# A change to a kernel

A Trainium2 kernel in Tile. Each change is traced through the code before it is run; then its result is given, and at the end why.

## The inputs

From the reference program:

~~~python
kernel_name = 'mk_gps_d2_gnn_r32_2c89e6'
~~~

The reference program's inputs, by name, type and shape:

~~~text
x: float32 [3125, 256]
src: int32 [53125]
dst: int32 [53125]
edge_type_64: int32 [53125]
edge_weight: float32 [53125]
L0_gnn_W: float32 [256, 256]
L0_gnn_b: float32 [256]
L0_mix_W_qkv: float32 [256, 768]
L0_mix_b_qkv: float32 [768]
L0_mix_W_out: float32 [256, 256]
L0_mix_b_out: float32 [256]
L0_ffn_router_w: float32 [32, 256]
L0_ffn_router_b: float32 [32]
L0_ffn_W1: float32 [32, 256, 64]
L0_ffn_b1: float32 [32, 64]
L0_ffn_W2: float32 [32, 64, 256]
L0_ffn_b2: float32 [32, 256]
L1_gnn_query_emb: float32 [256]
L1_gnn_Wq: float32 [256, 256]
L1_gnn_bq: float32 [256]
L1_gnn_Wk: float32 [256, 256]
L1_gnn_bk: float32 [256]
L1_gnn_Wv: float32 [256, 256]
L1_gnn_bv: float32 [256]
L1_gnn_rel_w: float32 [64, 64]
L1_gnn_Wo: float32 [256, 256]
L1_gnn_bo: float32 [256]
L1_gnn_gamma: float32 [256]
L1_gnn_beta: float32 [256]
L1_mix_W_qkv: float32 [256, 384]
L1_mix_W_out: float32 [128, 256]
L1_mix_b_out: float32 [256]
L1_ffn_W_gat: float32 [256, 16]
L1_ffn_att_src: float32 [4, 4]
L1_ffn_att_dst: float32 [4, 4]
L1_ffn_b_gat: float32 [16]
L1_ffn_ln_gamma: float32 [16]
L1_ffn_ln_beta: float32 [16]
L1_ffn_W1: float32 [4, 256, 512]
L1_ffn_b1: float32 [4, 512]
L1_ffn_W2: float32 [4, 512, 256]
L1_ffn_b2: float32 [4, 256]
L1_ffn_edge_index: int32 [2, 32768]
~~~

## The kernel

This version passes the check below. Parts that the changes do not touch are left out, as marked.

~~~python
import math
from contextlib import ExitStack
import numpy as np
import concourse.bacc as bacc
import concourse.bass as bass
import concourse.tile as tile
from concourse import mybir
from concourse.bass_utils import run_bass_kernel_spmd
from concourse.masks import make_identity
F32 = mybir.dt.float32
BF16 = mybir.dt.bfloat16
I32 = mybir.dt.int32
AF = mybir.ActivationFunctionType
OP = mybir.AluOpType
# ... lines 15 to 17 left out
P = 128
N = 3125
D = 256
KB = D // P
NT = 25
NP = NT * P
LAST = N - (NT - 1) * P
E = 53125
CB = 16
# ... lines 27 to 32 stand in the diff
BIG = 1e30
RE = 256
NR = C * P // RE
SW = 48
SG = 8
# ... lines 38 to 41 left out
GS = 40
COLS = [(a, min(512, NP - a)) for a in range(0, NP, 512)]
def rows(t):
    return P if t < NT - 1 else LAST
def row_bcast(ap, n):
    return bass.AP(tensor=ap.tensor, offset=ap.offset, ap=[[0, n], [1, ap.size()]])
class Net:
    def __init__(self, ctx, tc, ins, out):
        self.tc, self.nc, self.a, self.out = tc, tc.nc, ins, out
        nc = self.nc
        self.const = const = ctx.enter_context(tc.tile_pool(name="const", bufs=1))
        self.dram = ctx.enter_context(tc.tile_pool(name="dram", bufs=1, space=DRAM))
# ... lines 54 to 65 left out
        self.iota = const.tile([P, P], F32, name="iota")
        nc.gpsimd.iota(self.iota, pattern=[[1, P]], base=0, channel_multiplier=0,
                       allow_small_or_imprecise_dtypes=True)
        self.iotap = const.tile([P, 1], F32, name="iotap")
        nc.gpsimd.iota(self.iotap, pattern=[[0, 1]], base=0, channel_multiplier=1,
                       allow_small_or_imprecise_dtypes=True)
        self.before = const.tile([P, P], F32, name="before")
        nc.vector.tensor_scalar(self.before, self.iota, self.iotap, None, op0=OP.is_lt)
        self.ones = const.tile([P, P], F32, name="ones")
        nc.vector.memset(self.ones, 1.0)
        self.eps = const.tile([P, 2], F32, name="eps")
        nc.vector.memset(self.eps[:, 0:1], EPS)
        nc.vector.memset(self.eps[:, 1:2], 1e-7)
# ... lines 79 to 89 left out
    def layernorm(self, work, src, dst, rstd=None):
        nc = self.nc
        st = work.tile([P, 6], F32, name="ln_st")
        mv = work.tile([P, 2], F32, name="ln_mv")
# ... lines 94 to 99 left out
    def transpose_to(self, ps, src, dst):
        nc = self.nc
        pT = ps.tile([P, KB, P], F32, name="pT")
        for k in range(KB):
            nc.tensor.transpose(pT[:, k, :], src[:, k * P:(k + 1) * P], self.ident)
        nc.scalar.copy(dst, pT)
    def mm_rows(self, out, xT, w, bias=None):
        nc = self.nc
        for k in range(KB):
            nc.tensor.matmul(out, xT[:, k, :], w[:, k, :], start=(k == 0),
                             stop=(k == KB - 1 and bias is None))
        if bias is not None:
            nc.tensor.matmul(out, self.ones[0:1, :out.shape[0]], bias, start=False, stop=True)
    def load_kb(self, pool, name, ap, by=None):
        t = pool.tile([P, ap.shape[0] // P, ap.shape[1]], F32, name=name)
        (by or self.nc.scalar).dma_start(t, ap.rearrange("(k p) n -> p k n", p=P))
        return t
# ... lines 117 to 120 left out
    def graph(self):
# ... lines 122 to 130 left out
        self.first = const.tile([P, C], F32, name="first")
# ... lines 132 to 144 left out
        nc.vector.tensor_scalar(first, cnt, 0.0, None, op0=OP.is_equal)
    def layer0(self):
# ... lines 147 to 150 left out
        with ExitStack() as ctx:
            big = ctx.enter_context(tc.tile_pool(name="l0_big", bufs=1))
            work = ctx.enter_context(tc.tile_pool(name="l0_work", bufs=3))
            xT = big.tile([P, KB, NP], F32, name="xT")
            q2T = big.tile([P, KB, NP], F32, name="q2T")
            nq = big.tile([P, NT], F32, name="nq")
            w_y = self.load_kb(big, "w_y", a["gcn_wT"])
            w_kv = self.load_kb(big, "w_kv", a["mix0_wkv"])
            w_q = self.load_kb(big, "w_q", a["mix0_wq"])
            w_vT = self.load_kb(big, "w_vT", a["mix0_wvT"])
            w_o = self.load_kb(big, "w_o", a["mix0_wo"])
            b_qkv = self.load_row(big, "b_qkv", a["mix0_b"])
# ... lines 163 to 167 left out
            with tc.tile_pool(name="l0_ps1", bufs=2, space=PSUM) as ps:
                for t in range(NT):
                    xn = work.tile([P, D], F32, name="xn")
# ... lines 171 to 173 left out
                    py = ps.tile([P, D], F32, name="py")
# ... lines 175 to 179 left out
                for c in range(KB):
                    pw = ps.tile([P, D], F32, name="py")
# ... lines 182 to 185 left out
                pw = ps.tile([P, D], F32, name="py")
                self.mm_rows(pw[0:1], b_v.unsqueeze(2), w_o, b_o)
                nc.scalar.copy(b_vo, pw[0:1])
            with tc.tile_pool(name="l0_ps2", bufs=1, space=PSUM) as ps, \
                    tc.tile_pool(name="l0_acc", bufs=1, space=PSUM) as pacc:
                kvT = [pacc.tile([P, D], F32, name=f"kvT{k}") for k in range(KB)]
                csum = pacc.tile([1, D], F32, name="csum")
                for t in range(NT):
# ... lines 194 to 196 left out
                    pkv = ps.tile([P, 2 * D], F32, name="pkv", bufs=2)
# ... lines 198 to 202 left out
                    st = work.tile([P, 2, 6], F32, name="mx_st")
                    mv = work.tile([P, 2, 2], F32, name="mx_mv")
# ... lines 205 to 208 left out
                    sd = work.tile([P, 3, 2], F32, name="mx_sd")
                    nc.scalar.activation(sd[:, 0, :], mv[:, :, 1], AF.Sqrt, bias=self.eps[:, 1:2],
                                         scale=float(D))
# ... lines 212 to 214 left out
                    q2 = work.tile([P, D], F32, name="q2")
                    k2 = work.tile([P, D], F32, name="k2")
                    v = work.tile([P, D], F32, name="v")
                    sq = work.tile([P, 2, D], F32, name="sq")
                    nc.scalar.activation(q2, pq, AF.Square, bias=sd[:, 2, 0:1], scale=sd[:, 1, 0:1])
                    nc.scalar.activation(k2, pkv[:, 0:D], AF.Square, bias=sd[:, 2, 1:2],
                                         scale=sd[:, 1, 1:2])
# ... lines 222 to 230 left out
                kv = big.tile([P, KB, D], F32, name="kv")
                for k in range(KB):
                    nc.vector.tensor_copy(kv[:, k, :], kvT[k])
                cn = work.tile([1, D], F32, name="cn")
# ... lines 235 to 237 left out
                pc = ps.tile([P, KB], F32, name="pq")
# ... lines 239 to 241 left out
                rc = work.tile([P, KB], F32, name="rc")
                nc.vector.tensor_copy(rc, pc)
                kvo = big.tile([P, KB, D], F32, name="kvo")
                for c in range(KB):
                    pw = ps.tile([P, D], F32, name="pvo")
# ... lines 247 to 257 left out
            with tc.tile_pool(name="l0_edge", bufs=2) as ep, \
# ... lines 259 to 286 left out
                for t in range(NT):
                    for k in range(NTAB):
                        at = ep.tile([P, D], F32, name="at", bufs=6)
                        nc.sync.dma_start(at, agg[k][t * P:(t + 1) * P, :])
                        nc.vector.tensor_add(self.xs[:, t, :], self.xs[:, t, :], at)
    def experts(self):
# ... lines 293 to 295 left out
        with ExitStack() as ctx:
# ... lines 297 to 306 left out
            xT = big.tile([P, KB, NP], F32, name="xT")
# ... lines 308 to 312 left out
            nc.gpsimd.iota(mine.rearrange("p (e h) -> p e h", h=H), pattern=[[1, NE], [0, H]], base=0,
                           channel_multiplier=-1, allow_small_or_imprecise_dtypes=True)
# ... lines 315 to 319 left out
                    xn = work.tile([P, D], F32, name="xn")
# ... lines 321 to 415 left out
    def look_up(self, pool, ps, table, width, hi, ohr, out, g, n=4):
# ... lines 417 to 424 left out
    def layer1(self):
# ... lines 426 to 430 left out
        with ExitStack() as octx:
            keep = octx.enter_context(tc.tile_pool(name="l1_keep", bufs=1))
# ... lines 433 to 437 left out
            with ExitStack() as ctx:
# ... lines 439 to 455 left out
                xT = big.tile([P, KB, NP], F32, name="xT")
# ... lines 457 to 483 left out
                with tc.tile_pool(name="l1_ps2", bufs=2, space=PSUM) as ps, \
                        tc.tile_pool(name="l1_acc", bufs=1, space=PSUM) as pacc:
# ... lines 486 to 622 left out
    def routed(self):
# ... lines 624 to 627 left out
        with ExitStack() as octx:
            keep = octx.enter_context(tc.tile_pool(name="rt_keep", bufs=1))
            xT = keep.tile([P, KB, NP], F32, name="xT")
# ... lines 631 to 639 left out
            with ExitStack() as ctx:
# ... lines 641 to 648 left out
                first = big.tile([P, C2], F32, name="first")
# ... lines 650 to 657 left out
                with tc.tile_pool(name="rt_ps1", bufs=2, space=PSUM) as ps:
                    for t in range(NT):
                        xn = work.tile([P, D], F32, name="xn")
# ... lines 661 to 706 left out
                with tc.tile_pool(name="rt_edge2", bufs=1) as ep, \
                        tc.tile_pool(name="rt_ps3", bufs=3, space=PSUM) as ps, \
                        tc.tile_pool(name="rt_acc", bufs=1, space=PSUM) as pacc:
# ... lines 710 to 749 left out
                nc.scalar.activation(s[:, :, 2], s[:, :, 1], AF.Sqrt, bias=self.eps[:, 0:1],
                                     scale=1.0 / 16)
# ... lines 752 to 780 left out
            with tc.tile_pool(name="rt_h", bufs=2) as hp, \
                    tc.tile_pool(name="rt_ps4", bufs=3, space=PSUM) as ps:
                for n0, w in COLS:
                    for e in range(NE):
                        h = hp.tile([P, M, 512], F32, name="h")
                        for m in range(M):
# ... lines 787 to 790 left out
                            nc.scalar.activation(h[:, m, :w], ph[:, :w], AF.Gelu, bias=b1[:, e, m:m + 1])
                        for j in range(w // P):
# ... lines 793 to 797 left out
                            nc.tensor.matmul(po, self.ones[0:1, :], b2[:, e * D:(e + 1) * D],
# ... lines 799 to 801 left out
    def finish(self):
        nc = self.nc
        for t in range(NT):
            r = rows(t)
            nc.sync.dma_start(self.out[t * P:t * P + r, :], self.xs[:r, t, :])
class Fast(Net):
# ... lines 808 to 819 left out
    def load_terms(self, pool, work, name, ap):
        return self.terms(pool, name, self.load_row(work, name + "_f", ap, 3))
    def mm_rows(self, out, xT, w, bias=None):
        if bias is None or bias.shape[0] == 1:
            Net.mm_rows(self, out, xT, w, bias)
            return
        nc = self.nc
        for k in range(KB):
            nc.tensor.matmul(out, xT[:, k, :], w[:, k, :], start=(k == 0), stop=False)
        nc.tensor.matmul(out, self.ones3[:, :out.shape[0]], bias, start=False, stop=True)
    def prepare(self, ctx):
        tc, nc, a = self.tc, self.nc, self.a
        keep = ctx.enter_context(tc.tile_pool(name="pr_keep", bufs=1, reuse_waits="tile"))
        self.xtab = self.dram.tile([NP, D], F32, name="xtab")
        self.pid = keep.tile([P, NT], I32, name="pid")
        self.win = keep.tile([P, NT], I32, name="win")
        self.offs = keep.tile([P, 3, NT], I32, name="offs")
        self.deg = keep.tile([P, NT], F32, name="deg")
        self.deg1 = keep.tile([P, NT], F32, name="deg1")
        self.none = keep.tile([P, NT], I32, name="none")
# ... lines 840 to 845 stand in the diff
        for k in range(2):
            nc.vector.tensor_scalar(self.later[:, k:k + 1], self.iotap[:3], float(k), -1.0, op0=OP.is_gt,
                                    op1=OP.mult)
        with ExitStack() as ctx:
            one = ctx.enter_context(tc.tile_pool(name="pr_one", bufs=1, reuse_waits="tile"))
# ... lines 851 to 855 left out
            nc.gpsimd.iota(node, pattern=[[P, NT]], base=0, channel_multiplier=1,
                           allow_small_or_imprecise_dtypes=True)
# ... lines 858 to 863 left out
            for g in range(0, NT, G):
                gs = slice(g, g + G)
                for t in range(g, g + G):
                    scr = work.tile([P, RE], F32, name="scr")
                    nc.vector.scalar_tensor_tensor(scr[:, :NR], fb, node[:, t:t + 1], one256[:, :NR],
                                                   op0=OP.is_lt, op1=OP.mult,
                                                   accum_out=cnt[:, 0, t:t + 1])
                nc.vector.tensor_scalar(row[:, gs], cnt[:, 0, gs], -1.0, 0.0, op0=OP.add, op1=OP.max)
                nc.vector.tensor_copy(rowi[:, gs], row[:, gs])
                for t in range(g, g + G):
# ... lines 874 to 878 left out
                    nc.vector.scalar_tensor_tensor(scr, found, node[:, t:t + 1], one256,
                                                   op0=OP.is_lt, op1=OP.mult,
                                                   accum_out=cnt[:, 1, t:t + 1])
# ... lines 882 to 886 left out
            nc.vector.tensor_copy(parts[:, 0, :NT], self.iota[:, :NT])
            nc.vector.tensor_copy(parts[:, 1, :NT], self.iotap.to_broadcast([P, NT]))
            nc.vector.scalar_tensor_tensor(start, row, float(RE), cnt[:, 1], op0=OP.mult, op1=OP.add)
# ... lines 890 to 894 left out
            nc.vector.tensor_scalar(nexts[:, 0, :], self.iota, 1.0, self.iotap, op0=OP.add,
                                    op1=OP.is_equal)
            nc.vector.tensor_scalar(nexts[:, 1, :], self.iota, float(1 - P), self.iotap, op0=OP.add,
# ... lines 898 to 901 left out
            nc.vector.scalar_tensor_tensor(deg, pn[:, 0], float(RE), start, op0=OP.mult, op1=OP.subtract)
# ... lines 903 to 905 left out
            at = self.ordered(one, ps, deg, parts, self.place)
            nc.vector.scalar_tensor_tensor(self.pid, at[:, 0], float(P), at[:, 1], op0=OP.mult, op1=OP.add)
            sp = one.tile([P, NT], I32, name="sp")
            nc.vector.scalar_tensor_tensor(sp, at[:, 2], float(RE), at[:, 3], op0=OP.mult, op1=OP.add)
# ... lines 910 to 912 left out
            nc.vector.tensor_copy(self.deg, at[:, 4])
            nc.vector.tensor_scalar(self.deg1, self.deg, 1.0, None, op0=OP.max)
            nc.vector.tensor_scalar(self.none, self.deg, 0.0, None, op0=OP.is_equal)
            nc.vector.tensor_scalar(self.pidx, self.pid, float(N - 1), None, op0=OP.min)
            slots = one.tile([P, NT], F32, name="slots")
            for t in range(NT):
                nc.gpsimd.memset(slots[:, t:t + 1], float(SLOTS[t]))
# ... lines 920 to 928 left out
            nc.vector.tensor_tensor(many, self.deg, slots, op=OP.is_gt)
            nc.vector.tensor_reduce(bad[:, 1:2], many, axis=AX.X, op=OP.max)
            pf = ps.tile([1, 2], F32, name="g2a")
            nc.tensor.matmul(pf, self.ones[:, 0:1], bad, start=True, stop=True)
# ... lines 933 to 942 stand in the diff
        NJ, G = parts.shape[1], 5
        kind = one.tile([P, NT], F32, name="kind")
        nc.vector.tensor_scalar(kind, deg, float(NB - 1), -1.0, op0=OP.min, op1=OP.mult)
        nc.vector.tensor_scalar(kind, kind, float(NB - 1), None, op0=OP.add)
        oh = one.tile([P, NB, NT], BF16, name="oh")
        nc.vector.tensor_tensor(oh, self.iota[:, :NB].unsqueeze(2).to_broadcast([P, NB, NT]),
                                kind[:, None, :].to_broadcast([P, NB, NT]), op=OP.is_equal)
        since = one.tile([P, P], BF16, name="since")
        nc.vector.tensor_scalar(since, self.iota, self.iotap, -1.0, op0=OP.is_le, op1=OP.mult)
        onesb = one.tile([P, P], BF16, name="onesb")
        nc.vector.memset(onesb, 1.0)
        NQ = 3
# ... lines 955 to 960 left out
        last = one.tile([P, NQ], F32, name="last")
        for q in range(NQ):
# ... lines 963 to 968 left out
            nc.vector.tensor_copy(last[:, q:q + 1], flat[:, (q + 1) * Q * NT - 1:(q + 1) * Q * NT])
            carry = last[:, q:q + 1]
# ... lines 971 to 981 left out
        nc.vector.tensor_tensor(hi, self.iota[:, None, :NT].to_broadcast([P, NT, NT]),
# ... lines 983 to 986 left out
        for g in range(0, NT, G):
            gs = slice(g, g + G)
            nc.vector.tensor_tensor(lo, self.iota[:, None, :].to_broadcast([P, G, P]),
# ... lines 990 to 995 left out
        at = one.tile([P, NJ, NT], F32, name="at")
        nc.vector.tensor_copy(at, placed)
        return at
    def sources(self, ctx):
        tc, nc, a = self.tc, self.nc, self.a
        B = 8
        keep = self.lists
        self.src2 = keep.tile([P, C2], I32, name="gsrc")
        self.sidx2 = keep.tile([P, C2], I32, name="sidx2")
        self.pid2 = keep.tile([P, NT], I32, name="pid2")
        self.place2 = keep.tile([P, 2, NT], F32, name="place2")
        self.flag2 = keep.tile([1, 1], I32, name="flag2")
        self.gl = self.dram.tile([NP * GS + E2, 1], I32, name="gl")
        one = ctx.enter_context(tc.tile_pool(name="g2_one", bufs=1, reuse_waits="tile"))
        work = ctx.enter_context(tc.tile_pool(name="g2_work", bufs=2, reuse_waits="tile"))
# ... lines 1011 to 1020 stand in the diff
        nc.sync.dma_start(self.src2, a["gat_srcT"])
        w = NP * GS // 8
        fill = work.tile([P, w // P], I32, name="fill", bufs=1)
        nc.vector.memset(fill, NP)
        for k in range(8):
            nc.scalar.dma_start(self.gl[k * w:(k + 1) * w, :].rearrange("(p n) o -> p (n o)", p=P), fill)
        add = one.tile([P, NT, B + 1], F32, name="add2")
        nc.vector.memset(add, 0.0)
        on = one.tile([P, NT * (B + 1)], F32, name="on2")
        nc.vector.memset(on, 1.0)
        nc.vector.memset(on.rearrange("p (t c) -> p t c", t=NT)[:, :, 0:1], 0.0)
        yield
        for b in range(C2 // B):
            bl = slice(b * B, (b + 1) * B)
            dr = work.tile([P, B * P], I32, name="dr2", bufs=1)
            nc.sync.dma_start(dr, row_bcast(a["gat_dst_row"][b * B * P:(b + 1) * B * P], P))
            part = work.tile([P, 2, B], I32, name="part2")
            nc.vector.tensor_scalar(part[:, 0], dst[:, bl], 7, None, op0=OP.logical_shift_right)
            nc.vector.tensor_scalar(part[:, 1], dst[:, bl], P - 1, None, op0=OP.bitwise_and)
            partf = work.tile([P, 3, B], F32, name="partf2")
            nc.vector.tensor_copy(partf[:, :2], part)
            nc.vector.tensor_copy(partf[:, 2], dst[:, bl])
            lo = work.tile([P, B, P], BF16, name="lo2")
            nc.vector.tensor_tensor(lo, self.iota[:, None, :].to_broadcast([P, B, P]),
                                    partf[:, 1].unsqueeze(2).to_broadcast([P, B, P]), op=OP.is_equal)
            hi = work.tile([P, B, NT], BF16, name="hi2")
            nc.vector.tensor_tensor(hi, self.iota[:, None, :NT].to_broadcast([P, B, NT]),
                                    partf[:, 0].unsqueeze(2).to_broadcast([P, B, NT]), op=OP.is_equal)
            cnt = work.tile([P, B], F32, name="cnt2")
            yield
            rw = work.tile([P, B, P], BF16, name="rw2", bufs=1)
            for i in range(0, B, 4):
# ... lines 1053 to 1055 left out
                nc.scalar.copy(rw[:, i:i + 4], pt)
                yield
            pn = ps.tile([P, B, NT], F32, name="g2")
            for i in range(B):
                nc.tensor.matmul(pn[:, i, :], lo[:, i, :], hi[:, i, :], start=True, stop=True)
            for i in range(B):
                scr = work.tile([P, P], F32, name="scr2")
                nc.vector.scalar_tensor_tensor(
                    scr, dr[:, i * P:(i + 1) * P], partf[:, 2, i:i + 1], self.before,
                    op0=OP.is_equal, op1=OP.mult, accum_out=cnt[:, i:i + 1])
            yield
            nc.vector.tensor_copy(add[:, :, 1:], pn.rearrange("p c t -> p t c"))
            sums = work.tile([P, NT, B + 1], BF16, name="sums2")
            nc.vector.tensor_tensor_scan(sums.rearrange("p t c -> p (t c)"), on, add.rearrange("p t c -> p (t c)"),
                                         0.0, op0=OP.mult, op1=OP.add)
            nc.vector.tensor_copy(add[:, :, 0:1], sums[:, :, B:])
            yield
            pk = ps.tile([P, B, NT], F32, name="g2")
            for i in range(B):
                nc.tensor.matmul(pk[:, i, :], rw[:, i, :], sums[:, :, i], start=True, stop=True)
            yield
            got = work.tile([P, B, NT], F32, name="got2", bufs=1)
            nc.vector.tensor_mul(got, pk, hi)
            nc.vector.tensor_reduce(slot[:, bl], got, axis=AX.X, op=OP.add)
# ... lines 1080 to 1091 stand in the diff
    def source_order(self):
        tc, nc = self.tc, self.nc
        with tc.tile_pool(name="g2_end", bufs=1, reuse_waits="tile") as one,                 tc.tile_pool(name="g2_end_ps", bufs=1, space=PSUM, reuse_waits="tile") as ps:
            parts = one.tile([P, 5, NT], BF16, name="parts2")
            nc.vector.tensor_copy(parts[:, 0], self.iota[:, :NT])
# ... lines 1097 to 1099 left out
            at = self.ordered(one, ps, self.deg2, parts)
            nc.vector.tensor_copy(self.place2, at[:, 3:])
            nc.vector.scalar_tensor_tensor(self.pid2, at[:, 0], float(P), at[:, 1], op0=OP.mult, op1=OP.add)
            slots = one.tile([P, NT], F32, name="slots2")
            for t in range(NT):
                nc.gpsimd.memset(slots[:, t:t + 1], float(SLOTS2[t]))
            many = one.tile([P, NT], F32, name="many2")
            nc.vector.tensor_tensor(many, at[:, 2], slots, op=OP.is_gt)
# ... lines 1108 to 1110 left out
            nc.tensor.matmul(pf, self.ones[:, 0:1], bad, start=True, stop=True)
            nc.vector.tensor_copy(self.flag2, pf)
    def source_lists(self, n, to=None):
# ... lines 1114 to 1116 left out
        after = mybir.DependencyInfo(mybir.DependencyClass.NoSync, mybir.DependencyReason.DATA)
        done = self.listed
        for c in range(len(done), min(len(done) + n, self.placed_chunks)):
            ins = nc.gpsimd.indirect_dma_start(
                out=self.gl[:, :], out_offset=bass.IndirectOffsetOnAxis(ap=self.sidx2[:, c:c + 1], axis=0),
# ... lines 1122 to 1124 left out
                tc.add_manual_dep(ins, to.name, after, reason="spread")
            if c:
                was = done[max(0, c - NCH)]
                tc.add_manual_dep(ins, was.name, wait, reason="the scatter some before")
                tc.declare_no_dep(ins, group="gl", keep=[was], reason="other places")
# ... lines 1130 to 1135 stand in the diff
        self.nbrs = []
        rows_ = self.gl[:NP * GS, :].rearrange("(n g) o -> n (g o)", g=GS)
        for t in range(NT):
            if SLOTS2[t]:
                nb = self.lists.tile([P, GS], I32, name=f"nb{t}")
# ... lines 1141 to 1144 left out
                for to in self.last_scatters:
                    tc.add_manual_dep(ins.ins, to.name, wait, reason="the last scatters")
                self.nbrs.append(nb)
    def window_of(self, t):
        self.windows[t] = ed = self.slotted.tile([P, 3 * SW], I32, name="ed", bufs=3)
# ... lines 1150 to 1152 left out
    def edges_of(self, t):
        nc = self.nc
        S = SLOTS[t]
        ed = self.windows.pop(t)
# ... lines 1157 to 1170 left out
        nc.vector.scalar_tensor_tensor(wt, self.iota[:, :S], self.deg[:, t:t + 1],
                                       e3[:, 2, :S].bitcast(F32), op0=OP.is_lt, op1=OP.mult)
        void = self.slotted.tile([P, S], F32, name=f"void{t}")
        nc.vector.tensor_scalar(void, self.iota[:, :S], self.deg1[:, t:t + 1], -BIG, op0=OP.is_ge,
# ... lines 1175 to 1179 left out
    def relations(self, ctx):
        nc, a = self.nc, self.a
        HD, NR = 64, 64
        keep = ctx.enter_context(self.tc.tile_pool(name="rel_keep", bufs=1, side="right", reuse_waits="tile"))
# ... lines 1184 to 1233 left out
    def summing(self, ep, eps, w_y):
        nc = self.nc
        for t in range(NT):
# ... lines 1237 to 1240 left out
            for s0 in range(0, S, 4):
                g = ep.tile([P, 4, D], F32, name="g", bufs=4)
                for s in range(s0, min(s0 + 4, S)):
                    self.moved = nc.gpsimd.indirect_dma_start(
                        out=g[:, s % 4, :], out_offset=None, in_=self.xtab[:, :],
# ... lines 1246 to 1254 left out
                yield t
            aT = ep.tile([P, KB, P], F32, name="aT")
            both = eps.tile([P, 2, D], F32, name="sums")
            for k in range(KB):
                nc.tensor.transpose(both[:, 0, k * P:(k + 1) * P], acc[:, k * P:(k + 1) * P], self.ident)
            nc.scalar.copy(aT, both[:, 0].rearrange("p (k n) -> p k n", k=KB))
            yield t
# ... lines 1262 to 1268 stand in the diff
        ps = ctx.enter_context(tc.tile_pool(name="mx_ps", bufs=1, space=PSUM, reuse_waits="tile"))
        w_kv = self.load_kb(big, "w_kv", a["mix0_wkv"])
        w_q = self.load_kb(big, "w_q", a["mix0_wq"])
        w_vT = self.load_kb(big, "w_vT", a["mix0_wvT"])
        w_o = self.load_kb(big, "w_o", a["mix0_wo"])
        b_qkv = self.load_terms(big, big, "b_qkv", a["mix0_b"])
# ... lines 1275 to 1277 left out
        nc.scalar.dma_start(b_v, a["mix0_b"][2 * D:].rearrange("(k p) -> p k", p=P),
                            allow_slow_non_contiguous=True)
        w_vo = big.tile([P, KB, D], F32, name="w_vo")
        for c in range(KB):
            pw = ps.tile([P, D], F32, name="pqv", bufs=2)
            self.mm_rows(pw, w_vT[:, :, c * P:(c + 1) * P], w_o)
            nc.scalar.copy(w_vo[:, c, :], pw)
        b_v3 = big.tile([P, KB, 3], F32, name="b_v3")
        nc.vector.tensor_copy(b_v3, b_v.unsqueeze(2).to_broadcast([P, KB, 3]))
        b_vo = big.tile([3, D], F32, name="b_vo")
        nc.vector.tensor_add(b_o, b_o, b_g)
        pw = ps.tile([P, D], F32, name="pqv", bufs=2)
        self.mm_rows(pw[0:3], b_v3, w_o, b_o)
# ... lines 1291 to 1303 stand in the diff
            sd[t] = mv, work.tile([P, 2], F32, name="ln_sd")
            nc.vector.bn_stats(st, self.xs[:, t, :])
            nc.vector.bn_aggr(mv, st)
            nc.scalar.activation(sd[t][1][:, 0:1], mv[:, 1:2], AF.Sqrt, bias=self.eps[:, 0:1])
        def norm2(t):
            mv, r = sd.pop(t)
            xns[t] = work.tile([P, D], F32, name="xn")
            nc.vector.reciprocal(r[:, 1:2], r[:, 0:1])
            nc.vector.tensor_scalar(xns[t], self.xs[:, t, :], mv[:, 0:1], r[:, 1:2], op0=OP.subtract, op1=OP.mult)
        def turn(t):
            xTs[t] = work.tile([P, KB, P], F32, name="xT", bufs=2)
            self.transpose_to(ps, xns.pop(t), xTs[t])
# ... lines 1316 to 1395 stand in the diff
        nc.vector.tensor_scalar(nq, nq, 1.0 / math.sqrt(N), None, op0=OP.mult)
    def front(self, q2T, qT, kvtab, own):
        tc, nc, a = self.tc, self.nc, self.a
        NE, H = 32, 64
        M = NE * H // P
        with ExitStack() as ctx:
            big = ctx.enter_context(tc.tile_pool(name="l0_big", bufs=1, reuse_waits="tile"))
# ... lines 1403 to 1409 stand in the diff
            self.window_of(1)
            for t in range(NT):
                nc.gpsimd.indirect_dma_start(
                    out=self.xs[:, t, :], out_offset=None, in_=a["x"],
# ... lines 1414 to 1417 left out
            w_r = self.load_kb(fe, "w_r", a["route_wT"])
            b_r = self.load_terms(fe, fe, "b_r", a["route_b"])
            w1 = self.load_kb(fe, "w1", a["ex_w1"])
            w2 = self.load_kb(fe, "w2", a["ex_w2"])
# ... lines 1422 to 1426 left out
            nc.vector.tensor_scalar(up, self.iota[:, :NE], float(-NE), None, op0=OP.add)
            slotted = self.summing(ep, eps, w_y)
# ... lines 1429 to 1431 left out
                    if tiles[0] < upto:
                        tiles[0] = next(slotted)
            def counts(n=1):
                for _ in range(n):
# ... lines 1436 to 1451 stand in the diff
            ps = ctx.enter_context(tc.tile_pool(name="ff_ps", bufs=1, space=PSUM, reuse_waits="tile"))
            ctx.enter_context(tc.manual_schedule(
                engines={mybir.EngineType.Activation, mybir.EngineType.DVE, mybir.EngineType.PE}))
            mine = fb.tile([NE, NE, H], BF16, name="mine")
            nc.vector.tensor_tensor(mine, self.iota[:NE, :NE].unsqueeze(2).to_broadcast([NE, NE, H]),
# ... lines 1457 to 1459 left out
            w_kv = self.load_kb(fb, "w_kv1", a["rel_wkv"], nc.sync)
            w_qm = self.load_kb(fb, "w_qm", a["rel_wq_mix"], nc.sync)
            w_mq = self.load_kb(fb, "w_mq", a["mix1_wq"], nc.sync)
            w_mk = self.load_kb(fb, "w_mk", a["mix1_wk"], nc.sync)
# ... lines 1464 to 1472 left out
            def biased():
                nc.vector.tensor_scalar(qe, qe, 0.1, None, op0=OP.mult)
                nc.vector.tensor_copy(qe3, qe.unsqueeze(2).to_broadcast([P, KB, 3]))
                yield
                for j, (w, n, name) in enumerate(((w_kv, 2 * D, "rel_bkv"), (w_qm, D, "rel_bq"))):
# ... lines 1478 to 1482 left out
                    yield
# ... lines 1484 to 1487 left out
                    yield
            def chosen(ts, xT, out):
# ... lines 1490 to 1492 left out
                for j, t in enumerate(ts):
                    cols = slice(j * P, (j + 1) * P)
                    po = ps.tile([P, D], F32, name="ph", bufs=3)
                    self.mm_rows(po, q2T[:, :, t * P:(t + 1) * P], kvo)
                    nc.vector.scalar_tensor_tensor(self.xs[:, t, :], po, nq[:, t:t + 1],
                                                   self.xs[:, t, :], op0=OP.mult, op1=OP.add)
                    xn = fw.tile([P, D], F32, name="xn")
                    self.layernorm(fw, self.xs[:, t, :], xn)
                    yield
# ... lines 1502 to 1557 left out
            def projections(ts):
# ... lines 1559 to 1561 left out
                for j, t in enumerate(ts):
# ... lines 1563 to 1568 left out
                    pkv = ps.tile([P, 2 * D], F32, name="ph", bufs=3)
                    self.mm_rows(pkv, xT[:, :, cols], w_kv, biases[0])
                    kv = fw.tile([P, 2 * D], F32, name="kv")
# ... lines 1572 to 1610 left out
                pc = ps.tile([P, P], F32, name="ph", bufs=3)
# ... lines 1612 to 1630 left out
            xT = fw.tile([P, KB, 512], F32, name="xT")
# ... lines 1632 to 1644 left out
                    xT1 = fw.tile([P, KB, 512], F32, name="xT")
# ... lines 1646 to 1667 left out
    def layers(self):
# ... lines 1669 to 1673 left out
        with ExitStack() as octx:
            self.slotted = octx.enter_context(tc.tile_pool(name="slotted", bufs=1, reuse_waits="tile"))
# ... lines 1676 to 1683 left out
            with ExitStack() as mctx:
                one = mctx.enter_context(tc.tile_pool(name="l1_q2", bufs=1, side="right", reuse_waits="tile"))
                q2T = one.tile([P, KB, NP], F32, name="q2T")
# ... lines 1687 to 1689 left out
                with tc.tile_pool(name="l1_ctx", bufs=1, side="right", reuse_waits="tile") as cp, \
# ... lines 1691 to 1693 left out
                    ctx = cp.tile([P, P], F32, name="ctx")
# ... lines 1695 to 1700 left out
                    pc = ps.tile([P, P], F32, name="pk")
# ... lines 1702 to 1707 left out
            keep = octx.enter_context(tc.tile_pool(name="l1_keep", bufs=1, reuse_waits="tile"))
            w_o = self.load_kb(keep, "w_o", a["rel_wo"])
# ... lines 1710 to 1712 left out
            with tc.tile_pool(name="l1_edge", bufs=2, reuse_waits="tile") as ep, \
# ... lines 1714 to 1722 left out
                def scores(t, xq, q, typT, ohT):
# ... lines 1724 to 1726 left out
                    for g in range(0, S, 4):
# ... lines 1728 to 1733 left out
                        kv = ep.tile([P, 4, 2 * D], F32, name="kv", bufs=14)
# ... lines 1735 to 1810 left out
                        xn = ep.tile([P, D], F32, name="xn")
# ... lines 1812 to 1881 left out
    def routed_by_slots(self):
# ... lines 1883 to 1888 left out
        with ExitStack() as ctx:
            keep = ctx.enter_context(tc.tile_pool(name="rt_keep", bufs=1, reuse_waits="tile"))
# ... lines 1891 to 1925 left out
                ed = work.tile([P, max(SLOTS2) + 1, 20], F32, name="ed", bufs=3)
# ... lines 1927 to 2091 left out
                xT = work.tile([P, 4, KB, P], F32, name="xT", bufs=2)
# ... lines 2093 to 2185 left out
~~~

## The check

Each version is built for the chip and then run in the instruction-level simulator with its race detector on. The run must end, and the outputs must be finite and agree with the reference within bounds. A version can fail by a data race, a semaphore race, a deadlock, NaN or inf, wrong values, a read of memory that it has not written, or a refusal by the build. The simulator fills memory that was never written with NaN and refuses most reads of bytes that still belong to an earlier tile. Tile gives a tile its slot at its first write; tiles of one tag take their slots in the order in which the code first writes them, while other ready work may be reordered; a deadlock over slots is found when the kernel is built.

## Change 1, to the kernel above

~~~diff
--- before.py
+++ after.py
@@ -27,6 +27,7 @@
 C = 416
 E2 = 32768
 C2 = E2 // P
+NHEAD = 12
 NTAB = 2
 TR = NP + P
 EPS = 1e-5
@@ -840,6 +841,8 @@
         self.pidx = keep.tile([P, NT], I32, name="pidx")
         self.place = keep.tile([P, 2, NT], F32, name="place_of")
         flag = keep.tile([1, 1], I32, name="flag")
+        self.kvs = keep.tile([P, KB, D], F32, name="kvs")
+        self.cs = keep.tile([1, D], F32, name="cs")
         self.ones3 = keep.tile([3, P], BF16, name="ones3")
         nc.vector.memset(self.ones3, 1.0)
         self.later = keep.tile([3, 2], F32, name="later")
@@ -933,10 +936,34 @@
             bads = one.tile([1, 1], F32, name="bads")
             nc.vector.tensor_reduce(bads, pf, axis=AX.X, op=OP.add)
             nc.vector.tensor_copy(flag, bads)
+            w_kv = self.load_kb(one, "w_kv", a["mix0_wkv"])
+            b_kv = self.load_terms(one, one, "b_kv", a["mix0_b"][D:])
+            kvT = ps.tile([P, KB, D], F32, name="kvT")
+            csum = ps.tile([1, D], F32, name="csum")
+            def keys(t, xn):
+                xT = work.tile([P, KB, P], F32, name="xT", bufs=2)
+                self.transpose_to(ps, xn, xT)
+                pkv = ps.tile([P, 2 * D], F32, name="pkv", bufs=2)
+                self.mm_rows(pkv, xT, w_kv, b_kv)
+                k2 = work.tile([P, D], F32, name="k2", bufs=3)
+                v = work.tile([P, D], F32, name="v", bufs=3)
+                sq = work.tile([P, D], F32, name="sq", bufs=3)
+                r = self.key_norm(work, pkv)
+                self.key_squares(pkv, r, k2, v, sq)
+                return k2, v, sq
+            last = None
             for t in range(NT):
-                xn = work.tile([P, D], F32, name="xn")
+                now = None
+                xn = work.tile([P, D], F32, name="xn", bufs=8)
                 self.layernorm(work, self.xs[:, t, :], xn)
                 nc.sync.dma_start(self.xtab[t * P:(t + 1) * P, :], xn)
+                if t < NHEAD:
+                    now = t, *keys(t, xn)
+                if last:
+                    self.key_sums(kvT, csum, *last, 0, NHEAD - 1)
+                last = now
+            nc.scalar.copy(self.kvs, kvT)
+            nc.scalar.copy(self.cs, csum)
         return nc.values_load(flag, min_val=0, max_val=2 * P)
     def ordered(self, one, ps, deg, parts, places=None):
         nc = self.nc
@@ -1011,10 +1038,6 @@
         ps = ctx.enter_context(tc.tile_pool(name="g2_ps", bufs=1, space=PSUM, reuse_waits="tile"))
         dst = one.tile([P, C2], I32, name="dst2")
         slot = one.tile([P, C2], F32, name="slot2")
-        over = one.tile([P, C2], F32, name="over2")
-        other = one.tile([P, C2], F32, name="other2")
-        nc.gpsimd.iota(other, pattern=[[P, C2]], base=NP * GS, channel_multiplier=1,
-                       allow_small_or_imprecise_dtypes=True)
         self.placed_chunks = 0
         self.listed = []
         nc.sync.dma_start(dst, a["gat_dstT"])
@@ -1080,12 +1103,16 @@
             nc.vector.tensor_add(slot[:, bl], slot[:, bl], cnt)
             if b % 8 == 7:
                 cs = slice((b - 7) * B, (b + 1) * B)
-                nc.vector.tensor_scalar(over[:, cs], slot[:, cs], float(GS), None, op0=OP.is_ge)
+                over = work.tile([P, 8 * B], F32, name="over2", bufs=1)
+                other = work.tile([P, 8 * B], F32, name="other2", bufs=1)
+                nc.gpsimd.iota(other, pattern=[[P, 8 * B]], base=NP * GS + (b - 7) * B * P, channel_multiplier=1,
+                               allow_small_or_imprecise_dtypes=True)
+                nc.vector.tensor_scalar(over, slot[:, cs], float(GS), None, op0=OP.is_ge)
                 nc.vector.scalar_tensor_tensor(slot[:, cs], dst[:, cs], float(GS), slot[:, cs],
                                                op0=OP.mult, op1=OP.add)
-                nc.vector.tensor_sub(other[:, cs], other[:, cs], slot[:, cs])
-                nc.vector.tensor_mul(other[:, cs], other[:, cs], over[:, cs])
-                nc.vector.tensor_add(self.sidx2[:, cs], slot[:, cs], other[:, cs])
+                nc.vector.tensor_sub(other, other, slot[:, cs])
+                nc.vector.tensor_mul(other, other, over)
+                nc.vector.tensor_add(self.sidx2[:, cs], slot[:, cs], other)
                 self.placed_chunks = (b + 1) * B
         self.deg2 = keep.tile([P, NT], F32, name="deg2")
         nc.vector.tensor_scalar(self.deg2, add[:, :, 0], 255.0, None, op0=OP.min)
@@ -1130,6 +1157,30 @@
             tc.add_to_no_dep_group("gl", ins)
             done.append(ins)
         self.last_scatters = done[-NCH:]
+    def key_norm(self, work, pkv):
+        nc = self.nc
+        st = work.tile([P, 6], F32, name="mk_st")
+        mv = work.tile([P, 2], F32, name="mk_mv")
+        r = work.tile([P, 4], F32, name="mk_sd")
+        nc.vector.bn_stats(st, pkv[:, 0:D])
+        nc.vector.bn_aggr(mv, st)
+        nc.scalar.activation(r[:, 0:1], mv[:, 1:2], AF.Sqrt, bias=self.eps[:, 1:2], scale=float(D))
+        nc.vector.tensor_copy(r[:, 3:4], mv[:, 0:1])
+        return r
+    def key_squares(self, pkv, r, k2, v, sq):
+        nc = self.nc
+        nc.vector.reciprocal(r[:, 1:2], r[:, 0:1])
+        nc.vector.scalar_tensor_tensor(r[:, 2:3], r[:, 3:4], -1.0, r[:, 1:2], op0=OP.mult, op1=OP.mult)
+        nc.scalar.activation(k2, pkv[:, 0:D], AF.Square, bias=r[:, 2:3], scale=r[:, 1:2])
+        nc.scalar.copy(v, pkv[:, D:])
+        nc.scalar.activation(sq, k2, AF.Square)
+    def key_sums(self, kvT, csum, t, k2, v, sq, first, last):
+        nc = self.nc
+        r = rows(t)
+        for k in range(KB):
+            nc.tensor.matmul(kvT[:, k, :], v[:r, k * P:(k + 1) * P], k2[:r, :],
+                             start=(t == first and k == 0), stop=(t == last and k == KB - 1))
+        nc.tensor.matmul(csum, self.ones[:r, 0:1], sq[:r, :], start=(t == first), stop=(t == last))
     def neighbours(self):
         tc, nc = self.tc, self.nc
         wait = mybir.DependencyInfo(mybir.DependencyClass.Sync, mybir.DependencyReason.DATA)
@@ -1262,7 +1313,7 @@
             self.mm_rows(both[:, 1], aT, w_y)
             nc.vector.tensor_add(self.xs[:, t, :], self.xs[:, t, :], both[:, 1])
             yield t + 1
-    def first_mixer(self, ctx, q2T, nq, kvo):
+    def first_mixer(self, ctx, q2T, nq):
         tc, nc, a = self.tc, self.nc, self.a
         big = ctx.enter_context(tc.tile_pool(name="mx_big", bufs=1, reuse_waits="tile"))
         work = ctx.enter_context(tc.tile_pool(name="mx_work", bufs=3, reuse_waits="tile"))
@@ -1291,13 +1342,26 @@
         nc.scalar.copy(b_vo, pw[0:3])
         b_vo = self.terms(big, "b_vo3", b_vo)
         kvT = ps.tile([P, KB, D], F32, name="kvT")
-        sqs = big.tile([P, D], F32, name="sqs")
-        nc.vector.memset(sqs, 0.0)
+        csum = ps.tile([1, D], F32, name="csum")
         sd = {}
         made = {}
         squared = {}
         xns = {}
         xTs = {}
+        def fetch(t):
+            xns[t] = work.tile([P, D], F32, name="xr")
+            nc.sync.dma_start(xns[t], self.xtab[t * P:(t + 1) * P, :])
+        def keys(t):
+            pkv = ps.tile([P, 2, D], F32, name="pqv", bufs=2)
+            self.mm_rows(pkv.rearrange("p a d -> p (a d)"), xTs.pop(t), w_kv, b_qkv[:, D:])
+            made[t] = pkv.rearrange("p a d -> p (a d)")
+        def squares_k1(t):
+            made[t] = made[t], self.key_norm(work, made[t])
+        def squares_k2(t):
+            squared[t] = k2, v, sq = [work.tile([P, D], F32, name=n) for n in ("k2", "v", "sq")]
+            self.key_squares(*made.pop(t), k2, v, sq)
+        def sums(t):
+            self.key_sums(kvT, csum, t, *squared.pop(t), NHEAD, NT - 1)
         def norm1(t):
             st = work.tile([P, 6], F32, name="ln_st")
             mv = work.tile([P, 2], F32, name="ln_mv")
@@ -1316,80 +1380,86 @@
         def products(t):
             xT = xTs.pop(t)
             pqv = ps.tile([P, 2, D], F32, name="pqv", bufs=2)
-            pkv = ps.tile([P, 2 * D], F32, name="pkv", bufs=2)
             self.mm_rows(pqv[:, 0], xT, w_q, b_qkv[:, 0:D])
-            self.mm_rows(pkv, xT, w_kv, b_qkv[:, D:])
             self.mm_rows(pqv[:, 1], xT, w_vo, b_vo)
-            made[t] = pqv, pkv
+            made[t] = pqv
         def squares1(t):
-            pqv, pkv = made[t]
-            st = work.tile([P, 2, 6], F32, name="mx_st")
-            mv = work.tile([P, 2, 2], F32, name="mx_mv")
-            r = work.tile([P, 3, 2], F32, name="mx_sd")
-            nc.vector.bn_stats(st[:, 0, :], pqv[:, 0])
-            nc.vector.bn_stats(st[:, 1, :], pkv[:, 0:D])
-            for k in range(2):
-                nc.vector.bn_aggr(mv[:, k, :], st[:, k, :])
-            nc.scalar.activation(r[:, 0, :], mv[:, :, 1], AF.Sqrt, bias=self.eps[:, 1:2],
-                                 scale=float(D))
-            made[t] = pqv, pkv, mv, r
+            pqv = made[t]
+            st = work.tile([P, 6], F32, name="mx_st")
+            mv = work.tile([P, 2], F32, name="mx_mv")
+            r = work.tile([P, 3], F32, name="mx_sd")
+            nc.vector.bn_stats(st, pqv[:, 0])
+            nc.vector.bn_aggr(mv, st)
+            nc.scalar.activation(r[:, 0:1], mv[:, 1:2], AF.Sqrt, bias=self.eps[:, 1:2], scale=float(D))
+            made[t] = pqv, mv, r
         def squares2(t):
-            pqv, pkv, mv, r = made.pop(t)
-            nc.vector.reciprocal(r[:, 1, :], r[:, 0, :])
-            nc.vector.scalar_tensor_tensor(r[:, 2, :], mv[:, :, 0], -1.0, r[:, 1, :],
-                                           op0=OP.mult, op1=OP.mult)
-            q2 = work.tile([P, D], F32, name="q2")
-            k2 = work.tile([P, D], F32, name="k2")
-            v = work.tile([P, D], F32, name="v")
-            sq = work.tile([P, 2, D], F32, name="sq", bufs=2)
-            nc.scalar.activation(q2, pqv[:, 0], AF.Square, bias=r[:, 2, 0:1], scale=r[:, 1, 0:1])
-            nc.scalar.activation(k2, pkv[:, 0:D], AF.Square, bias=r[:, 2, 1:2],
-                                 scale=r[:, 1, 1:2])
-            nc.scalar.copy(v, pkv[:, D:])
+            pqv, mv, r = made.pop(t)
+            nc.vector.reciprocal(r[:, 1:2], r[:, 0:1])
+            nc.vector.scalar_tensor_tensor(r[:, 2:3], mv[:, 0:1], -1.0, r[:, 1:2], op0=OP.mult, op1=OP.mult)
+            squared[t] = q2 = work.tile([P, D], F32, name="q2")
+            sq = work.tile([P, D], F32, name="sq2", bufs=2)
+            nc.scalar.activation(q2, pqv[:, 0], AF.Square, bias=r[:, 2:3], scale=r[:, 1:2])
             nc.vector.tensor_add(self.xs[:, t, :], self.xs[:, t, :], pqv[:, 1])
-            nc.scalar.activation(sq[:, 0, :], q2, AF.Square, accum_out=nq[:, t:t + 1])
-            nc.scalar.activation(sq[:, 1, :], k2, AF.Square)
-            squared[t] = q2, k2, v, sq
-        def sums(t):
-            q2, k2, v, sq = squared.pop(t)
-            r = rows(t)
-            self.transpose_to(ps, q2, q2T[:, :, t * P:(t + 1) * P])
-            for k in range(KB):
-                nc.tensor.matmul(kvT[:, k, :], v[:r, k * P:(k + 1) * P], k2[:r, :],
-                                 start=(t == 0 and k == 0), stop=(t == NT - 1 and k == KB - 1))
-            nc.vector.tensor_add(sqs[:r], sqs[:r], sq[:r, 1, :])
+            nc.scalar.activation(sq, q2, AF.Square, accum_out=nq[:, t:t + 1])
+        def turned(t):
+            self.transpose_to(ps, squared.pop(t), q2T[:, :, t * P:(t + 1) * P])
         def there(f, t):
             if 0 <= t < NT:
                 f(t)
-        for t in range(-2, NT + 2):
-            there(turn, t + 1)
-            there(sums, t - 2)
+        def those(f, t):
+            if NHEAD <= t < NT:
+                f(t)
+        for t in range(NHEAD, NHEAD + 2):
+            fetch(t)
+        yield 0
+        for t in range(NHEAD - 1, NT + 2):
+            those(fetch, t + 2 if t + 2 > NHEAD + 1 else -1)
+            those(turn, t + 1)
+            those(sums, t - 2)
+            those(keys, t)
+            those(squares_k1, t - 1)
+            there(norm1, t + 3 - NT)
+            yield 0
+            those(squares_k2, t - 1)
+            there(norm2, t + 3 - NT)
+            yield 0
+        for k in range(KB):
+            nc.vector.tensor_add(self.kvs[:, k, :], self.kvs[:, k, :], kvT[:, k, :])
+        cn = work.tile([1, D], F32, name="cn", bufs=1)
+        nc.vector.tensor_add(self.cs, self.cs, csum)
+        rc = work.tile([P, KB], F32, name="rc", bufs=1)
+        def scale(step):
+            if step == 0:
+                nc.scalar.activation(cn, self.cs, AF.Sqrt)
+            if step == 1:
+                nc.vector.tensor_scalar_max(cn, cn, 1e-12)
+                nc.vector.reciprocal(cn, cn)
+            if step == 2:
+                pc = ps.tile([P, KB], F32, name="csum")
+                for k in range(KB):
+                    nc.tensor.matmul(pc[:, k:k + 1], cn[:, k * P:(k + 1) * P], self.ones[0:1, 0:1],
+                                     start=True, stop=True)
+                nc.scalar.copy(rc, pc)
+            if step == 3:
+                pws = ps.tile([P, KB, D], F32, name="kvT")
+                for c in range(KB):
+                    self.mm_rows(pws[:, c, :], self.kvs[:, :, c * P:(c + 1) * P], w_o)
+                for c in range(KB):
+                    nc.vector.tensor_scalar(self.kvs[:, c, :], pws[:, c, :], rc[:, c:c + 1], None, op0=OP.mult)
+        for t in range(0, NT + 2):
+            there(turn, t + 1 if t else -1)
+            if t == 0:
+                turn(0)
+                turn(1)
+            there(turned, t - 2)
             there(products, t)
-            there(norm1, t + 2)
+            there(norm1, t + 2 if t > 1 else -1)
             there(squares1, t - 1)
-            yield 0
-            there(norm2, t + 2)
+            yield 1
+            there(norm2, t + 2 if t > 1 else -1)
             there(squares2, t - 1)
-            yield 1
-        kv = big.tile([P, KB, D], F32, name="kv")
-        for k in range(KB):
-            nc.vector.tensor_copy(kv[:, k, :], kvT[:, k, :])
-        cn = work.tile([1, D], F32, name="cn")
-        csum = ps.tile([1, D], F32, name="pqv", bufs=2)
-        nc.tensor.matmul(csum, self.ones[:, 0:1], sqs, start=True, stop=True)
-        nc.scalar.activation(cn, csum, AF.Sqrt)
-        nc.vector.tensor_scalar_max(cn, cn, 1e-12)
-        nc.vector.reciprocal(cn, cn)
-        pc = ps.tile([P, KB], F32, name="pqv", bufs=2)
-        for k in range(KB):
-            nc.tensor.matmul(pc[:, k:k + 1], cn[:, k * P:(k + 1) * P], self.ones[0:1, 0:1],
-                             start=True, stop=True)
-        rc = work.tile([P, KB], F32, name="rc")
-        nc.vector.tensor_copy(rc, pc)
-        for c in range(KB):
-            pw = ps.tile([P, D], F32, name="pqv", bufs=2)
-            self.mm_rows(pw, kv[:, :, c * P:(c + 1) * P], w_o)
-            nc.vector.tensor_scalar(kvo[:, c, :], pw, rc[:, c:c + 1], None, op0=OP.mult)
+            scale(t - 4)
+            yield 2
         nc.scalar.activation(nq, nq, AF.Sqrt)
         nc.vector.tensor_scalar_max(nq, nq, 1e-12)
         nc.vector.reciprocal(nq, nq)
@@ -1403,7 +1473,7 @@
             ep = ctx.enter_context(tc.tile_pool(name="l0_edge", bufs=2, reuse_waits="tile"))
             eps = ctx.enter_context(tc.tile_pool(name="l0_eps", bufs=1, space=PSUM, reuse_waits="tile"))
             nq = big.tile([P, NT], F32, name="nq")
-            kvo = big.tile([P, KB, D], F32, name="kvo")
+            kvo = self.kvs
             w_y = self.load_kb(big, "w_y", a["gcn_wT"])
             self.windows = {}
             self.window_of(0)
@@ -1436,16 +1506,14 @@
                     next(counted, None)
             self.edges_of(0)
             with ExitStack() as mctx:
-                mixer = self.first_mixer(mctx, q2T, nq, kvo)
+                mixer = self.first_mixer(mctx, q2T, nq)
                 step = next(mixer)
                 mctx.enter_context(tc.manual_schedule(
                     engines={mybir.EngineType.Activation, mybir.EngineType.DVE, mybir.EngineType.PE}))
-                at = 0
                 while step is not None:
-                    at += 1
-                    if at > 6:
+                    if step == 2:
                         slots()
-                        counts(step)
+                    counts()
                     step = next(mixer, None)
             fb = ctx.enter_context(tc.tile_pool(name="ff_big", bufs=1, reuse_waits="tile"))
             fw = ctx.enter_context(tc.tile_pool(name="ff_work", bufs=2, reuse_waits="tile"))
~~~

### Trace

1. Hunks in order.
 - `NHEAD = 12`: a split of the 25 node tiles.
 - `prepare`, keep pool: new tiles `kvs` [128,2,256] and `cs` [1,256].
 - `prepare`, tile loop: keys of tiles 0..11; new PSUM tags `kvT`, `csum`, `pkv` (bufs 2), `pT`; `xn` bufs 8; copies to `kvs` and `cs`.
 - `sources`: `over2` and `other2` become 64-column work tiles and the iota moves into the block loop.
 - New `key_norm`, `key_squares`, `key_sums`.
 - `first_mixer`: signature, `csum` bank, `fetch`/`keys` from `xtab`, two loops in place of one, `scale` in four steps.
 - `front`: `kvo = self.kvs`; `slots()` only after `yield 2`; `counts()` after every yield.

2. `prepare` keys. t=0: `now = 0, k2, v, sq`, and `last` is None. t=1: `key_sums(..., 0, ..., 0, 11)` starts both groups. At t=12 tile 11 is summed with `stop`, then `last` is None. Every tile enters once. In `kvT`, `start` is set only for `t == first and k == 0`. The Trainium skill's PSUM page says such a start clears the bits of the whole bank, so the k=1 half finds its bits clear and overwrites, then accumulates. `csum` is its own tile, hence its own bank. The sums are right.

3. Operands there. `bn_stats` reads PSUM on VectorE; `scalar.activation` reads PSUM and writes SBUF; the matmuls take SBUF operands. `r[:, 3:4]` is written by the copy in `key_norm` before `key_squares` reads it, and columns 0, 1 and 2 are written in order. `cs` has one partition, as does `csum`. All legal.

4. Does the order of nodes matter? Prepared keys use the original order, while queries use the gathered `xs`. The key sum runs over all nodes and `rows(24)=53` cuts the pad in original order, so the total does not depend on the permutation. The pad rows of `xs` are filled in lines left out. Nothing printed turns this into a fault.

5. `sources`. At b=7: `cs` = 0..63, base `NP*GS + 0`. At b=31: (31-7)*8*128 = 24576, equal to 128 times column 192. The old pattern gave `NP*GS + 128*c + p`, so the values match. `over` and `other` are written in full before they are read. Closed.

6. `first_mixer`, first loop: `range(11, 27)`. `fetch(12)` and `fetch(13)` come before it. t=11: the fetch argument is -1, then `turn(12)`. t=12: `fetch(14)`, `turn(13)`, `keys(12)`. t=23: `turn(24)`. t=24: `keys(24)`. t=25: `squares_k1(24)`, `squares_k2(24)`. t=26: `sums(24)`. `xr` holds at most three live tiles in 3 slots. Groups run from `NHEAD` to 24, start and stop correct. The key side closes.

7. The same loop also normalises query tiles: `there(norm1, t + 3 - NT)` and `there(norm2, t + 3 - NT)`. t=22 gives 0, 23 gives 1, 24 gives 2, 25 gives 3, 26 gives 4. So `norm2` writes `xn` five times. `those(turn, ...)` in this loop only admits 12..24, so none of tiles 0..4 is turned there. The first readers are `turn(0)` and `turn(1)` in the second loop at t=0. `xn` comes from `mx_work` with `bufs=3`. Tiles 0, 1 and 2 fill all three slots, and `norm2(3)` at t=25 needs the slot of `xn(0)`, which is released only after the transposes of `turn(0)`.

8. Is a later reader enough for a deadlock? The region is under `manual_schedule` for Activation, DVE and PE, so those engines are taken to keep the written order. DVE stops at the `tensor_scalar` of `norm2(3)`. PE need not stop by that alone: `turn(0)` reads only `xn(0)`, already written, and `pT`, whose last copy belongs to `turn(24)` at t=23. If nothing on PE between the two points needed DVE, `turn(0)` would run and free the slot. The work between has to be listed.

9. PE work between `norm2(3)` (t=25, second half) and `turn(0)`: `sums(24)`, and the `counts()` calls. `sums(24)` needs `squares_k2(24)`, whose DVE part lies before `norm2(3)`; it is clear. The driver calls `counts()` after every yield. Call 1 follows the initial `yield 0`; for loop trip t, with i=t-11, the first half is followed by call 2+2i and the second by call 3+2i. So `norm2(3)` is followed by call 31, the first half of t=26 by call 32, `norm2(4)` by call 33, and then comes `turn(0)`.

10. What those calls emit. `sources` yields once after setup, then six times per block: after `cnt`, twice in the `rw` loop, after the `scr` loop, after `sums`, after `pk`. Call n has place (n-2) mod 6. Call 31: 29 mod 6 = 5, the `pk` matmuls; their `sums` come from call 30, before `norm2(3)`. Call 32: place 0, the tail of the block with `got`, then the next block's DVE writes of `lo` and `hi`. Call 33: place 1, the first half of `rw`, whose PE work lies in left-out lines but feeds `nc.scalar.copy(rw[:, i:i + 4], pt)` from a PSUM `pt`; `rw` then serves as the stationary operand against `sums`, consistent with a transpose of `lo`. The generator is not exhausted: 32 blocks give about 190 yields.

11. The circle: DVE `norm2(3)` waits for `xn(0)`'s release; `xn(0)` waits for PE `turn(0)`; PE `turn(0)` stands behind call 33's work on `lo`; `lo` of call 32 stands behind `norm2(3)` on DVE. Could another phase of `counted` escape? If lines left out advance it beforehand, the phase shifts. One phase then lets `norm2(3)` through: when the three calls are the second `rw` step, the `pn` step and the `sums` step. `norm2(4)` must pass likewise, needing `turn(1)`, whose `pT` needs ACT's copy for `turn(0)`. Printed lines show no earlier call, and the count from 1 lands on a blocking phase.

12. Is `norm2(4)` even needed? The second loop calls `norm1(t + 2 if t > 1 ...)`: t=2 gives 4 again. Tile 4 is normalised twice and the first `xns[4]` is overwritten unread. `xs[:, 4]` has not yet been changed by `squares2(4)` at t=5. `slots()` has run after t=0 and t=1 only, and each tile needs several yields. The value is harmless, but the look-ahead indeed exceeds three buffers.

13. Remaining places. Scale: t=4..7 gives steps 0..3. `csum`'s tag is reused for `pc` after `self.cs` has taken the old sum; `kvT`'s tag for `pws` after the adds. `self.kvs` is overwritten only after both `mm_rows` are written in code. `pqv` with 2 slots: `squares1` and `squares2` trail by one. PSUM in `mx_ps` falls from 6 banks (`pT`, `pqv`x2, `pkv`x2, `kvT`) to 5. No second fault.

14. Weighing: sums, iota, banks and operands close. The look-ahead of five `xn` tiles on three slots, with PE work from `counts()` between writer and first reader, forms a cycle. This rests on the written engine order and on the phase of `counted` found in step 10. The forecast is a slot deadlock, found when the kernel is built.

Verdict before the run: it deadlocks (chance of passing: 22 in 100).

### Result

The version deadlocked.

~~~text
DeadlockException: Deadlock detected!
Tile g_2511 (needed by I-2514, InstDMACopy from kernel.py::1295) is waiting for a slot of tag 'g' (without tag= or offset=, a tile's tag is its name) of pool 'l0_edge' (bufs=4); all of that tag's slots are held by g_2210, g_2277, g_2356, g_2442.
Tile ed_3808 (needed by I-3811, InstDMACopy from kernel.py::1201) is waiting for a slot of tag 'ed' (without tag= or offset=, a tile's tag is its name) of pool 'slotted' (bufs=3); all of that tag's slots are held by ed_1163, ed_2206, ed_3130.
Tile other2_4671 (needed by I-4672, InstIota from kernel.py::1108) is waiting for a slot of tag 'other2' (without tag= or offset=, a tile's tag is its name) of pool 'g2_work' (bufs=1); all of that tag's slots are held by other2_2779.
Tile dr2_2298 (needed by I-2299, InstDMACopy from kernel.py::1059) is waiting for a slot of tag 'dr2' (without tag= or offset=, a tile's tag is its name) of pool 'g2_work' (bufs=1); all of that tag's slots are held by dr2_2120.
Tile xn_2113 (needed by I-2115, InstTensorScalarPtr from kernel.py::1376) is waiting for a slot of tag 'xn' (without tag= or offset=, a tile's tag is its name) of pool 'mx_work' (bufs=3); all of that tag's slots are held by xn_1951, xn_2011, xn_2073.
If the tiles on a line above must be live at the same time, raise bufs= for their tag or give some of them another tag.
  line 2245, in kernel: with tile.TileContext(nc) as tc, ExitStack() as ctx:
~~~

## Trying a fix

Steps 7, 8 and 11 found it: xn_2113 is the fourth `xn` on the three slots held by xn_1951, xn_2011 and xn_2073, and the `g`, `ed`, `other2` and `dr2` lines likely follow from it. The look-ahead must keep every slot's reader before its next writer.

~~~diff
--- before.py
+++ after.py
@@ -1419,8 +1419,8 @@
             those(keys, t)
             those(squares_k1, t - 1)
-            there(norm1, t + 3 - NT)
+            there(norm1, t - NT)
             yield 0
             those(squares_k2, t - 1)
-            there(norm2, t + 3 - NT)
+            there(norm2, t - NT)
             yield 0
         for k in range(KB):
@@ -1454,8 +1454,8 @@
             there(turned, t - 2)
             there(products, t)
-            there(norm1, t + 2 if t > 1 else -1)
+            there(norm1, t + 2)
             there(squares1, t - 1)
             yield 1
-            there(norm2, t + 2 if t > 1 else -1)
+            there(norm2, t + 2)
             there(squares2, t - 1)
             scale(t - 4)
~~~

The first loop now normalises only tiles 0 and 1, at t=25 and 26; the second loop normalises 2 at t=0, 3 at t=1, and so on, each once. Tile 3 takes its slot after `turn(0)` in written order, so the circle is gone and no space is added. Tiles 2 and 3 are still read before the sums are likely to reach them. A fault hidden in the later phase of `slots()` and `counts()`, partly left out, remains the risk. Chance of passing: 77 in 100.

The patched version passed the check.

The run confirms that the check passes with tiles 0 and 1 made at t = 25 and 26 and the rest in the second loop; it was not run on a chip. The patch cures the fault and adds no slots. It gives up the early normalising of tiles 2 to 4 in the first loop, of which tile 2 could have stayed within three slots. No run tested the two halves apart.

## Why change 1 failed

Tile releases a slot only after the last access to its tile, write or read, so where an engine keeps its written order, a write that waits for the slot must not stand on it ahead of work that this access waits for, directly or through other engines. `manual_schedule` is taken to keep each engine's written order, as its name and the result suggest. Before the change, one loop wrote `turn(t + 1)` ahead of `norm2(t + 2)`, so the transposes that freed a slot stood before the write that needed it.

On a chip. The build stops while the instructions are being ordered, so no program exists and nothing reaches a chip.

The trace in hindsight. The verdict before the run was right. Step 7 decided it, and steps 8 to 11 argued the circle between PE and DVE.

Step 10 is false in "Call 31: 29 mod 6 = 5, the `pk` matmuls" and "Call 32: place 0". After I-2115 four numbers remain before dr2_2120, which fit the `got` tile, multiply, reduce and add. So call 31 is likely place 0, call 32 place 1 and call 33 place 2.

Step 11 then errs in "`lo` of call 32": it is call 31's, and PE likely stops at call 32, in left-out lines. Left-out lines likely advance the generator once before the mixer. The shifted phase still blocks, and the result settles that doubt.

Step 12 rested partly on left-out lines of `slots()`. No run shows its claim that the value is harmless; in the patched version tile 4 is normalised once.

To carry over. When a software pipeline is split into two loops, count the look-ahead tiles written before the loop that holds their first reader, and compare with `bufs`. Under a manual order, list what other engines must do in between.
